# A change to a kernel

A Trainium2 kernel in Tile. Each change is traced through the code before it is run; then its result is given, and at the end why.

## The kernel

This version passes the check below.

~~~python
import itertools
from contextlib import ExitStack
import concourse.bass as bass
import concourse.tile as tile
from concourse import mybir
from concourse.masks import make_identity, make_upper_triangular
from concourse._compat import with_exitstack
FP = mybir.dt.float32
AF = mybir.ActivationFunctionType
ALU = mybir.AluOpType
AX = mybir.AxisListType
PSUM = bass.MemoryType.PSUM
P = 128
EPS = 1e-5
HD = 16
HS = 32
HPG = P // HS
TOP = 2
I32 = mybir.dt.int32
U32 = mybir.dt.uint32
BF = mybir.dt.bfloat16
@with_exitstack
def kernel_body(
    ctx: ExitStack,
    tc: tile.TileContext,
    x: bass.AP,
    ctxT: bass.AP,
    gates: bass.AP,
    wq: bass.AP,
    bq: bass.AP,
    wk: bass.AP,
    bk: bass.AP,
    wv: bass.AP,
    bv: bass.AP,
    w1: bass.AP,
    b1: bass.AP,
    w2: bass.AP,
    b2: bass.AP,
    wgT: bass.AP,
    wuT: bass.AP,
    wdT: bass.AP,
    wrT: bass.AP,
    rb: bass.AP,
    sel: bass.AP,
    order: bass.AP,
    out: bass.AP,
):
    nc = tc.nc
    B, D, M = ctxT.shape
    NT, H = x.shape
    S = NT // B
    NTB = S // P
    G = wq.shape[1] // P
    NG = B * G
    NH = G * HPG
    KC = D // 2
    NKT = -(-M // P)
    NCH = 4
    CH = -(-M // NCH)
    chunks = [(c * CH, min(CH, M - c * CH)) for c in range(NCH)]
    NW = M // S
    assert S == NTB * P and NW * S < M and M - NW * S <= P and NTB * NW + 1 == NKT
    ktiles = [(t * P, min(P, M - t * P)) for t in range(NKT)]
    NE = wgT.shape[0]
    NR = NE - 1
    I = wgT.shape[2]
    NI = I // P
    NF = w1.shape[1] // P
    SCALE = 1.0 / HD**0.5
    const = ctx.enter_context(tc.tile_pool(name="const", bufs=1))
    resid = ctx.enter_context(tc.tile_pool(name="resid", bufs=1))
    ident = const.tile([P, P], FP, name="ident")
    make_identity(nc, ident)
    xs = []
    for b in range(B):
        xb = resid.tile([P, NTB, H], FP, name=f"xb{b}")
        xs.append(xb)
    def load_x(b):
        nc.sync.dma_start(
            out=xs[b], in_=x[b * S : (b + 1) * S, :].rearrange("(t p) h -> p t h", p=P)
        )
    x2T = resid.tile([P, 2, NT], FP, name="x2T")
    TILES = (TOP * NT + NR * (P - 1)) // P
    rows_x = tc.dram_tile([NT, H], FP, name="rows_x")
    rows_y = tc.dram_tile([TOP * NT, H], FP, name="rows_y")
    lgt = resid.tile([P, NT // P, NR], FP, name="lgt")
    def load_expert(e, w):
        nc.sync.dma_start(
            out=w[:, 0:2, :], in_=wgT[e].rearrange("(c p) i -> p c i", p=P)
        )
        nc.sync.dma_start(
            out=w[:, 2:4, :], in_=wuT[e].rearrange("(c p) i -> p c i", p=P)
        )
        nc.sync.dma_start(
            out=w[:, 4:6, :].rearrange("p c (k h) -> p (c k) h", h=H),
            in_=wdT[e].rearrange("(c p) h -> p c h", p=P),
        )
    gt = const.tile([P, 2], FP, name="gt")
    bq_t = const.tile([P, G], FP, name="bq_t")
    b1_t = const.tile([P, NF], FP, name="b1_t")
    rb_t = const.tile([P, NR], FP, name="rb_t")
    ord_t = const.tile([P, NR], FP, name="ord_t")
    wr_t = const.tile([P, 2, NR], FP, name="wr_t")
    w_sh = resid.tile([P, 6, I], FP, name="w_sh")
    last = ExitStack()
    p2 = last.enter_context(tc.tile_pool(name="p2", bufs=2))
    p1 = last.enter_context(tc.tile_pool(name="p1", bufs=1))
    w1_t = p1.tile([P, 2, NF * P], FP, name="w1_t")
    w2_t = p1.tile([P, NF, H], FP, name="w2_t")
    b2_t = p1.tile([P, H], FP, name="b2_t")
    xattn = ExitStack()
    sp2 = xattn.enter_context(tc.tile_pool(name="sp2", bufs=2, side="right"))
    sp1 = xattn.enter_context(tc.tile_pool(name="sp1", bufs=1, side="right"))
    esp = xattn.enter_context(tc.tile_pool(name="esp", bufs=10, side="right"))
    wq_t = sp1.tile([P, 2, G * P], FP, name="wq_t")
    wq_d = sp1.tile([P, 2, NH * HD], FP, name="wq_d")
    bq_d = sp1.tile([P, 2], FP, name="bq_d")
    wk_t = sp1.tile([KC + 1, 2, NH * HD], FP, name="wk_t")
    wv_t = sp1.tile([KC + 1, 2, G * P], FP, name="wv_t")
    ps_ms = ctx.enter_context(tc.tile_pool(name="ps_ms", bufs=1, space=PSUM))
    ps_av = ctx.enter_context(tc.tile_pool(name="ps_av", bufs=1, space=PSUM))
    ps_sc = xattn.enter_context(tc.tile_pool(name="ps_sc", bufs=3, space=PSUM))
    ps_mx = xattn.enter_context(tc.tile_pool(name="ps_mx", bufs=3, space=PSUM))
    ctx_t = sp1.tile([KC + 1, 2, M], FP, name="ctx_t")
    nc.vector.memset(ctx_t[KC : KC + 1, 1, :], 1.0)
    ks = [sp1.tile([P, M], FP, name=f"ks_{n}") for n in range(3)]
    qs = [sp1.tile([P, S], FP, name=f"qs_{n}") for n in range(2)]
    vs = [sp1.tile([P, NH, HS], FP, name=f"vs_{n}") for n in range(NKT + 2)]
    neg = sp1.tile([P, NTB, HPG, HS], FP, name="neg")
    for t in ks:
        nc.gpsimd.memset(t, 1.0)
    nc.gpsimd.memset(neg, 0.0)
    for n, t in enumerate(vs):
        engine = nc.gpsimd if n % 2 else nc.vector
        engine.memset(t[:, :, HD:], 1.0)
    def load_ctx(b, parts=((0, M),)):
        for o, n in parts:
            nc.sync.dma_start(
                out=ctx_t[:KC, :, o : o + n],
                in_=ctxT[b].rearrange("(c p) m -> p c m", p=KC)[:, :, o : o + n],
            )
    wk_slots = p1.tile([P, NF, S], FP, tag="hid", name="wk_slots")[: KC + 1, :2, :]
    def first_loads():
        nc.scalar.dma_start(out=wk_slots[:KC], in_=wk.rearrange("(c p) n -> p c n", p=KC))
        nc.sync.dma_start(
            out=wk_slots[KC : KC + 1, 1, :].rearrange("o (g p) -> o g p", p=P),
            in_=bk.rearrange("(o p) g -> o g p", o=1),
        )
        load_ctx(0, chunks[:2])
        load_x(0)
        load_ctx(0, chunks[2:])
        nc.sync.dma_start(out=wq_t, in_=wq.rearrange("(c p) n -> p c n", p=P))
        nc.scalar.dma_start(out=bq_t, in_=bq)
        nc.scalar.dma_start(out=gt, in_=gates.partition_broadcast(P))
        nc.scalar.dma_start(
            out=wv_t[KC : KC + 1, 1, :], in_=bv.rearrange("(o n) -> o n", o=1)
        )
        nc.sync.dma_start(out=wv_t[:KC], in_=wv.rearrange("(c p) n -> p c n", p=KC))
    def other_loads():
        for n in range(2):
            nc.sync.dma_start(
                out=bq_d[n * HPG * HD : (n + 1) * HPG * HD, :],
                in_=bq.rearrange("(j r) (h g) -> g j r h", r=HS, g=2)[n, :, :HD, :],
            )
        for b in range(1, B):
            load_x(b)
        for h in range(NH):
            nc.sync.dma_start(
                out=w1_t[h * HD % P : h * HD % P + HD, h * HD // P, :],
                in_=w1[h * HS : h * HS + HD, :],
            )
        nc.sync.dma_start(out=b1_t, in_=b1)
        nc.sync.dma_start(out=w2_t, in_=w2.rearrange("(c p) n -> p c n", p=P))
        nc.sync.dma_start(out=b2_t, in_=b2.partition_broadcast(P))
        nc.sync.dma_start(out=rb_t, in_=rb.partition_broadcast(P))
        nc.sync.dma_start(out=ord_t, in_=order.partition_broadcast(P))
        nc.sync.dma_start(out=wr_t, in_=wrT.rearrange("(c p) e -> p c e", p=P))
    tg = const.tile([P, 2], FP, name="tg")
    def ln_stats(mv, t, src):
        st = p2.tile([P, 6], FP, tag="bnst")
        nc.vector.bn_stats(st, src)
        nc.vector.bn_aggr(mv[:, t, :], st)
    mv1 = const.tile([P, NT // P, 2], FP, name="mv1")
    rstd1 = const.tile([P, NT // P], FP, name="rstd1")
    mv2 = const.tile([P, NT // P, 2], FP, name="mv2")
    rstd2 = const.tile([P, NT // P], FP, name="rstd2")
    xnT, qT, qA, mxs = {}, {}, {}, {}
    qd, kd, hid, oR, oS, oT, toks, ys = {}, {}, {}, {}, {}, {}, {}, {}
    def side():
        return ps_ms.tile([P, S], FP, tag="ms", name="ms")
    def rows(b):
        return slice(b * NTB, (b + 1) * NTB)
    def stats1(b, t):
        ln_stats(mv1, b * NTB + t, xs[b][:, t, :])
    def rstd_of(b, mv, rstd, engine):
        var = p2.tile([P, NTB], FP, tag="var")
        nc.vector.tensor_scalar(var, mv[:, rows(b), 1], EPS, None, ALU.add)
        first = p2.tile([P, NTB], I32, tag="first")
        nc.vector.tensor_scalar(first, var.bitcast(I32), 1, None, ALU.arith_shift_right)
        nc.vector.tensor_scalar(first, first, -1.0, float(0x5F3759DF), ALU.mult, ALU.add)
        y = first.bitcast(FP)
        engine.tensor_scalar(var, var, -0.5, None, ALU.mult)
        for n in range(3):
            sq = p2.tile([P, NTB], FP, tag="sq")
            engine.tensor_tensor(sq, y, y, ALU.mult)
            engine.tensor_tensor(sq, sq, var, ALU.mult)
            to = rstd[:, rows(b)]
            if engine is nc.vector:
                engine.scalar_tensor_tensor(to, sq, 1.5, y, ALU.add, ALU.mult)
            else:
                engine.tensor_scalar(sq, sq, 1.5, None, ALU.add)
                engine.tensor_tensor(to, y, sq, ALU.mult)
            y = to
    xn = {}
    def apply(b, mv, rstd, engine):
        xn[b] = p2.tile([P, NTB, H], FP, tag="xn", name=f"xn_{b}")
        for t in range(NTB):
            tt = b * NTB + t
            engine.tensor_scalar(
                xn[b][:, t, :],
                xs[b][:, t, :],
                mv[:, tt, 0:1],
                rstd[:, tt : tt + 1],
                ALU.subtract,
                ALU.mult,
            )
    def turned(b, c, dst, ps):
        ps = side() if ps is None else ps
        for t in range(NTB):
            nc.tensor.transpose(
                ps[:, t * P : (t + 1) * P], xn[b][:, t, c * P : (c + 1) * P], ident
            )
        nc.scalar.copy(dst, ps)
    def make_xnT(b, c, ps=None):
        if c == 0:
            xnT[b] = sp1.tile([P, 2, S], FP, tag="xnT", name=f"xnT_{b}")
        turned(b, c, xnT[b][:, c, :], ps)
    def half_of(h):
        return slice(0, S) if h is None else slice(h * S // 2, (h + 1) * S // 2)
    def home_of(i):
        qT[i] = qs[i % 2]
        mxs[i] = sp2.tile([P, NTB, HPG, NCH], FP, tag="mxs", name=f"mxs_{i}")
    def first_q(i, ps=None):
        home_of(i)
        ps = side() if ps is None else ps
        for c in range(2):
            nc.tensor.matmul(
                ps,
                lhsT=wq_t[:, c, i * P : (i + 1) * P],
                rhs=xnT[0][:, c, :],
                start=(c == 0),
                stop=(c == 1),
            )
        nc.scalar.activation(qT[i], ps, AF.Identity, bias=bq_t[:, i : i + 1])
    def make_q(b, h2, h):
        ps = side()
        n = half_of(h)
        for c in range(2):
            nc.tensor.matmul(
                ps[:, n],
                lhsT=wq_d[:, c, h2 * P : (h2 + 1) * P],
                rhs=xnT[b][:, c, n],
                start=(c == 0),
                stop=(c == 1),
            )
        if not h:
            qd[b, h2] = sp1.tile([P, S], FP, tag="qd", name=f"qd_{b}_{h2}")
        nc.scalar.activation(
            qd[b, h2][:, n], ps[:, n], AF.Identity, bias=bq_d[:, h2 : h2 + 1]
        )
    def spread_q(i):
        b, g = divmod(i, G)
        home_of(i)
        for j in range(HPG):
            r = (g % 2 * HPG + j) * HD
            nc.sync.dma_start(
                out=qT[i][j * HS : j * HS + HD, :], in_=qd[b, g // 2][r : r + HD, :]
            )
    def make_k(b, h2, part, ps=None):
        if part == 0:
            kd[b, h2] = sp1.tile([P, M], FP, tag="kd", bufs=2, name=f"kd_{b}_{h2}")
        o, n = chunks[part]
        ps = side() if ps is None else ps
        for c in range(2):
            r = slice(0, KC + c)
            nc.tensor.matmul(
                ps[:, :n],
                lhsT=wk_t[r, c, h2 * P : (h2 + 1) * P],
                rhs=ctx_t[r, c, o : o + n],
                start=(c == 0),
                stop=(c == 1),
            )
        nc.scalar.copy(kd[b, h2][:, o : o + n], ps[:, :n])
    def spread(i, queues=(nc.sync,)):
        b, g = divmod(i, G)
        for j in range(HPG):
            r = (g % 2 * HPG + j) * HD
            queues[j % len(queues)].dma_start(
                out=ks[i % 3][j * HS : j * HS + HD, :], in_=kd[b, g // 2][r : r + HD, :]
            )
    def v_of(b, kt):
        return vs[(b * NKT + kt) % (NKT + 2)]
    def make_v(b, kt):
        o, n = ktiles[kt]
        ps = side()
        heads = wv_t.rearrange("p c (h d) -> p c h d", d=HS)
        for c in range(2):
            r = slice(0, KC + c)
            nc.tensor.matmul(
                ps[:n, : NH * HD],
                lhsT=ctx_t[r, c, o : o + n],
                rhs=heads[r, c, :, :HD],
                start=(c == 0),
                stop=(c == 1),
            )
        nc.scalar.copy(
            v_of(b, kt)[:n, :, :HD],
            ps[:n, : NH * HD].rearrange("p (h d) -> p h d", d=HD),
        )
    def slot_of(j):
        return slice(j * HS, (j + 1) * HS)
    REST = M - NW * S
    def maximum(i, u, j, ps, n=0):
        last = u == NTB * NW
        qb, c = (n, NW) if last else divmod(u, NW)
        nc.tensor.matmul(
            ps[:, n * REST : (n + 1) * REST] if last else ps,
            lhsT=qT[i][slot_of(j), qb * P : (qb + 1) * P],
            rhs=ks[i % 3][slot_of(j), c * S : min(c * S + S, M)],
            start=True,
            stop=True,
        )
    def reduce_max(i, u, j, ps):
        if u < NTB * NW:
            qb, c = divmod(u, NW)
            nc.vector.tensor_reduce(mxs[i][:, qb, j, c : c + 1], ps, AX.X, ALU.max)
        else:
            nc.vector.tensor_reduce(
                mxs[i][:, :, j, NW : NW + 1].rearrange("p t o -> p (t o)"),
                ps[:, : NTB * REST].rearrange("p (t k) -> p t k", k=REST),
                AX.X,
                ALU.max,
            )
    def run(burst):
        made = []
        for first, then, at, j, pool, tag in burst:
            made.append(pool.tile([P, S], FP, tag=tag, name=tag))
            first(*at, j, made[-1])
        for n in range(1, NTB):
            for (first, then, at, j, pool, tag), ps in zip(burst, made):
                if first is maximum and at[1] == NTB * NW:
                    first(*at, j, ps, n)
        return [lambda b=b, ps=ps: b[1](*b[2], b[3], ps) for b, ps in zip(burst, made)]
    def negate(i):
        nc.vector.tensor_reduce(
            neg[:, :, :, HD : HD + 1].rearrange("p t j o -> p (t j o)"),
            mxs[i].rearrange("p t j c -> p (t j) c"),
            AX.X,
            ALU.max,
            negate=True,
        )
    negT = {}
    def turn_neg(i):
        negT[i] = side()
        for t in range(NTB):
            nc.tensor.transpose(
                negT[i][:, t * P : (t + 1) * P],
                neg[:, t].rearrange("p j d -> p (j d)"),
                ident,
            )
    def qA_add(i):
        qA[i] = sp2.tile([P, S], FP, tag="qA", name=f"qA_{i}")
        nc.vector.tensor_tensor(qA[i], qT[i], negT[i], ALU.add)
    def score(i, kt, j, ps):
        o, n = ktiles[kt]
        r = slot_of(j)
        nc.tensor.matmul(
            ps[:n, :], lhsT=ks[i % 3][r, o : o + n], rhs=qA[i][r, :], start=True, stop=True
        )
    es, avs = {}, {}
    def exponent(i, kt, j, ps):
        n = ktiles[kt][1]
        es[(i * NKT + kt) % 2, j] = esp.tile([P, S], FP, tag="es", name="es")
        nc.scalar.activation(es[(i * NKT + kt) % 2, j][:n], ps[:n], AF.Exp, scale=SCALE)
    av = {}
    def add_values(i, kt, h=None):
        b, g = divmod(i, G)
        if kt == 0:
            av[i] = ps_av.tile([P, S], FP, tag="av", name=f"av_{i}")
        n = ktiles[kt][1]
        cols = half_of(h)
        for j in range(HPG):
            nc.tensor.matmul(
                av[i][j * HS : (j + 1) * HS, cols],
                lhsT=v_of(b, kt)[:n, g * HPG + j, :],
                rhs=es[(i * NKT + kt) % 2, j][:n, cols],
                start=(kt == 0),
                stop=(kt == NKT - 1 and h != 0),
            )
        if kt == NKT - 1 and h != 0:
            avs[i] = p2.tile([P, S], FP, tag="avs", name=f"avs_{i}")
            nc.vector.tensor_copy(avs[i], av[i])
    def collect(i):
        b, g = divmod(i, G)
        if g % 2 == 0:
            oR[b] = p1.tile([P, S], FP, tag="oR", name=f"oR_{i}")
            oS[b] = p1.tile([P, S], FP, tag="oS", name=f"oS_{i}")
        for j in range(HPG):
            r = (g % 2 * HPG + j) * HD
            for n, to in enumerate((oR[b], oS[b])):
                o = j * HS + n * HD
                nc.sync.dma_start(out=to[r : r + HD, :], in_=avs[i][o : o + HD, :])
    LOTS = 8
    def divide(b, h2, t):
        if h2 == t == 0:
            oT[b] = p1.tile([P, 2, S], FP, tag="oT", name=f"oT_{b}")
        n = slice(t * S // LOTS, (t + 1) * S // LOTS)
        nc.vector.reciprocal(oS[b][:, n], oS[b][:, n])
        nc.vector.tensor_tensor(oT[b][:, h2, n], oR[b][:, n], oS[b][:, n], ALU.mult)
    def normalize(i):
        b, g = divmod(i, G)
        if g == 2:
            toks[b] = p1.tile([P, NTB, P], FP, tag="oS", name=f"toks_{b}")
        ps = side()
        for t in range(NTB):
            nc.tensor.transpose(
                ps[:, t * P : (t + 1) * P], avs[i][:, t * P : (t + 1) * P], ident
            )
        heads = ps.rearrange("p (t j d) -> p t j d", j=HPG, d=HS)
        rec = p2.tile([P, NTB, HPG, 1], FP, tag="rec")
        nc.vector.reciprocal(
            rec.rearrange("p t j o -> p t (j o)"),
            heads[:, :, :, HD : HD + 1].rearrange("p t j o -> p t (j o)"),
        )
        nc.vector.tensor_tensor(
            toks[b].rearrange("p t (h d) -> p t h d", d=HD)[
                :, :, g % 2 * HPG : (g % 2 + 1) * HPG, :
            ],
            heads[:, :, :, :HD],
            rec.to_broadcast([P, NTB, HPG, HD]),
            ALU.mult,
        )
    def make_oT(b):
        ps = side()
        for t in range(NTB):
            nc.tensor.transpose(ps[:, t * P : (t + 1) * P], toks[b][:, t, :], ident)
        nc.scalar.copy(oT[b][:, 1, :], ps)
    def mlp_in(b, f, h=None):
        if f == 0 and not h:
            hid[b] = p1.tile([P, NF, S], FP, tag="hid", name=f"hid_{b}")
        ps = side()
        n = half_of(h)
        for c in range(2):
            nc.tensor.matmul(
                ps[:, n],
                lhsT=w1_t[:, c, f * P : (f + 1) * P],
                rhs=oT[b][:, c, n],
                start=(c == 0),
                stop=(c == 1),
            )
        nc.scalar.activation(hid[b][:, f, n], ps[:, n], AF.Relu, bias=b1_t[:, f : f + 1])
    def mlp_out(b, t, h=None):
        ps = side()
        n = slice(0, H) if h is None else slice(h * H // 2, (h + 1) * H // 2)
        for f in range(NF):
            nc.tensor.matmul(
                ps[:, n],
                lhsT=hid[b][:, f, t * P : (t + 1) * P],
                rhs=w2_t[:, f, n],
                start=(f == 0),
                stop=(f == NF - 1),
            )
        if not h:
            ys[b, t] = p2.tile([P, H], FP, tag="y", name=f"y_{b}_{t}")
        nc.vector.tensor_tensor(ys[b, t][:, n], ps[:, n], b2_t[:, n], ALU.add)
    def residual(b, t):
        xt = xs[b][:, t, :]
        nc.vector.scalar_tensor_tensor(xt, ys[b, t], tg[:, 0:1], xt, ALU.mult, ALU.add)
        ln_stats(mv2, b * NTB + t, xt)
    def route(b, part):
        if part == 0:
            nc.sync.dma_start(
                out=rows_x[b * S : (b + 1) * S, :].rearrange("(t p) h -> p t h", p=P),
                in_=xn[b],
            )
        if part < 2:
            turned(b, part, x2T[:, part, b * S : (b + 1) * S], None)
            return
        ts = range(NTB // 2 * (part - 2), NTB // 2 * (part - 1))
        ps = side().rearrange("p (t e) -> p t e", t=NTB)[:, : len(ts), :NR]
        for n, t in enumerate(ts):
            tt = b * NTB + t
            for c in range(2):
                nc.tensor.matmul(
                    ps[:, n, :],
                    lhsT=x2T[:, c, tt * P : (tt + 1) * P],
                    rhs=wr_t[:, c, :],
                    start=(c == 0),
                    stop=(c == 1),
                )
        nc.vector.tensor_tensor(
            lgt[:, b * NTB + ts[0] : b * NTB + ts[-1] + 1, :],
            ps,
            rb_t.unsqueeze(1).to_broadcast([P, len(ts), NR]),
            ALU.add,
        )
    LAST = NG * NKT - 1
    late = {s: [] for s in range(-2, LAST + 1)}
    large = set()
    def put(where, i, kt, work, *args):
        if where is late and work not in (spread, spread_q, collect, divide, load_ctx, load_expert, stats1, rstd_of, apply, residual):
            large.add(i * NKT + kt)
        where[i * NKT + kt].append(lambda: work(*args))
    def put_all(i, kts, pieces):
        for kt, piece in zip(kts, pieces, strict=True):
            put(late, i, kt, *piece)
    for b in range(B):
        i = b * G
        nb = b + 1 if b + 1 < B else None
        for g in range(G):
            if i + g:
                put(late, i + g, *((1, normalize) if i + g == NG - 1 else (0, collect)), i + g - 1)
        if b:
            put_all(i, range(NCH), [(make_k, b, 1, part) for part in range(NCH)])
            put(late, i, NCH - 1, spread, i + 2)
            put_all(i, range(2, 2 + LOTS), [(divide, b - 1, 1, t) for t in range(LOTS)])
        put_all(i, (4, 5), [(make_q, b, 1, h) for h in range(2)])
        put(late, i, 5, spread_q, i + 2)
        put(late, i + 1, 0, spread, i + 3)
        put(late, i + 1, 2, spread_q, i + 3)
        if b:
            mlp = [(mlp_in, b - 1, n % NF, n // NF) for n in range(2 * NF)]
            put_all(i, (7, 8, 9, 10, 12), mlp[: NF + 1])
            put_all(i + 1, (0, 1, 2), mlp[NF + 1 :])
            for n in range(2 * NTB):
                put(late, i + 1, 3 + n, mlp_out, b - 1, n // 2, n % 2)
                if n % 2:
                    put(late, i + 1, 4 + n, residual, b - 1, n // 2)
            put(late, i + 1, 11, rstd_of, b - 1, mv2, rstd2, nc.gpsimd)
            put(late, i + 1, 11, apply, b - 1, mv2, rstd2, nc.gpsimd)
            put_all(i + 2, (8, 9, 10, 12), [(route, b - 1, n) for n in range(4)])
        put_all(i + 2, range(2, 2 + LOTS), [(divide, b, 0, t) for t in range(LOTS)])
        if nb:
            put(late, i, 4, load_ctx, nb)
            for t in range(NTB):
                put(late, i, 6 + t, stats1, nb, t)
            put(late, i + 1, 3, rstd_of, nb, mv1, rstd1, nc.gpsimd)
            put(late, i + 1, 3, apply, nb, mv1, rstd1, nc.gpsimd)
            if not b:
                put(late, i + 1, 8, load_expert, 0, w_sh)
            put_all(i + 2, range(NCH), [(make_k, nb, 0, part) for part in range(NCH)])
            put(late, i + 2, NCH - 1, spread, i + 4)
            put_all(i + 2, (4, 5), [(make_xnT, nb, c) for c in range(2)])
            put_all(i + 2, (6, 7), [(make_q, nb, 0, h) for h in range(2)])
            put(late, i + 2, 7, spread_q, i + 4)
            put(late, i + 3, 0, spread, i + 5)
            put(late, i + 3, 2, spread_q, i + 5)
            vals = [(make_v, nb, kt) for kt in range(NKT)]
            put_all(i + 1, (12,), vals[:1])
            put_all(i + 3, [kt for kt in range(NKT) if kt != NKT - 2], vals[1:])
    for kt in range(NKT - NCH, NKT):
        put(late, 0, kt - (NKT - NCH) - 2, make_v, 0, kt)
    def step(s):
        scores = divmod(s + 1, NKT) if 0 <= s + 1 <= LAST else None
        mi, u = divmod(s + 2, NKT)
        maxima = (mi + 1, u) if mi + 1 < NG else None
        turning = u == 0 and mi < NG
        halves = maxima and s > 0 and s % NKT and s not in large
        if turning:
            negate(mi)
        for half in range(2):
            burst = []
            for n in range(2):
                if scores and not maxima and not half:
                    burst.append((score, exponent, scores, 2 * n, ps_sc, "sc"))
                    burst.append((score, exponent, scores, 2 * n + 1, ps_mx, "mx"))
                if scores and maxima:
                    burst.append((score, exponent, scores, 2 * half + n, ps_sc, "sc"))
                if maxima:
                    burst.append((maximum, reduce_max, maxima, 2 - 2 * half + n, ps_mx, "mx"))
            empty = run(burst)
            if half and turning:
                qA_add(mi)
            for bank in empty:
                bank()
            if not half:
                if s >= 0:
                    add_values(*divmod(s, NKT), 0 if halves else None)
                if turning:
                    turn_neg(mi)
        if halves:
            add_values(*divmod(s, NKT), 1)
        for work in late[s]:
            work()
    with tc.manual_schedule(
        engines={
            mybir.EngineType.PE,
            mybir.EngineType.Activation,
            mybir.EngineType.DVE,
            mybir.EngineType.SP,
        }
    ):
        first_loads()
        for c in range(2):
            r = slice(0, KC + c)
            nc.scalar.copy(
                wk_t[r, c, :].rearrange("p (h d) -> p h d", d=HD),
                wk_slots[r, c, :].rearrange("p (h d) -> p h d", d=HS)[:, :, :HD],
            )
        for t in range(NTB):
            stats1(0, t)
        rstd_of(0, mv1, rstd1, nc.vector)
        apply(0, mv1, rstd1, nc.vector)
        for part in range(NCH):
            pool, tag = (ps_mx, "mx") if part == NCH - 1 else (ps_sc, "sc")
            make_k(0, 0, part, ps=pool.tile([P, S], FP, tag=tag, name="k0"))
        spread(0, (nc.sync, nc.scalar, nc.sync, nc.sync))
        make_k(0, 1, 0)
        for c in range(2):
            make_xnT(0, c, ps_mx.tile([P, S], FP, tag="mx", name="xnT0"))
        first_q(0, ps_sc.tile([P, S], FP, tag="sc", name="q0"))
        spread(1)
        for u in range(NKT):
            banks = [(ps_mx, "mx") if j % 2 else (ps_sc, "sc") for j in range(HPG)]
            for bank in run([(maximum, reduce_max, (0, u), j, *banks[j]) for j in range(HPG)]):
                bank()
            if u == 0:
                first_q(1)
            elif u < NCH:
                make_k(0, 1, u)
            else:
                make_v(0, u - NCH)
            if u == NCH:
                spread(2)
                other_loads()
                nc.scalar.activation(tg, gt, AF.Tanh)
                for c in range(2):
                    nc.scalar.copy(
                        wq_d[:, c, :].rearrange("p (h d) -> p h d", d=HD),
                        wq_t[:, c, :].rearrange("p (h d) -> p h d", d=HS)[:, :, :HD],
                    )
        for s in range(-2, LAST + 1):
            step(s)
    xattn.close()
    w_pool = ctx.enter_context(tc.tile_pool(name="w_pool", bufs=1, side="right"))
    up_pool = ctx.enter_context(tc.tile_pool(name="up_pool", bufs=2, side="right"))
    ps_g = ctx.enter_context(tc.tile_pool(name="ps_g", bufs=2, space=PSUM))
    ps_u = ctx.enter_context(tc.tile_pool(name="ps_u", bufs=2, space=PSUM))
    ps_o = ctx.enter_context(tc.tile_pool(name="ps_o", bufs=2, space=PSUM))
    w_all = w_pool.tile([P, NR, 6, I], FP, name="w_all")
    for e in range(NR):
        load_expert(e + 1, w_all[:, e])
    wd_sh = w_sh[:, 4:6, :].rearrange("p c (k h) -> p (c k) h", h=H)
    def shared_pieces(b):
        hT, gp = {}, {}
        def half(f, ps, off):
            for c in range(2):
                nc.tensor.matmul(
                    ps,
                    lhsT=w_sh[:, off + c, f * P : (f + 1) * P],
                    rhs=x2T[:, c, b * S : (b + 1) * S],
                    start=(c == 0),
                    stop=(c == 1),
                )
        def gate(f):
            gp[f] = ps_g.tile([P, S], FP, tag="g", name="gp")
            half(f, gp[f], 0)
        def up(f):
            ps = ps_u.tile([P, S], FP, tag="u", name="up")
            half(f, ps, 2)
            sg = up_pool.tile([P, S], FP, tag="sg")
            nc.scalar.activation(sg, gp[f], AF.Silu)
            hT[f] = up_pool.tile([P, S], FP, tag="hT", name=f"hT_{b}_{f}", bufs=6)
            nc.vector.tensor_tensor(hT[f], sg, ps, ALU.mult)
        def down(t):
            op = ps_o.tile([P, H], FP, tag="o", name="op")
            for f in range(NI):
                nc.tensor.matmul(
                    op,
                    lhsT=hT[f][:, t * P : (t + 1) * P],
                    rhs=wd_sh[:, f, :],
                    start=(f == 0),
                    stop=(f == NI - 1),
                )
            xt = xs[b][:, t, :]
            nc.vector.scalar_tensor_tensor(xt, op, tg[:, 1:2], xt, ALU.mult, ALU.add)
        for f in range(NI):
            yield lambda: gate(f)
            yield lambda: up(f)
        for t in range(NTB):
            yield lambda: down(t)
    shared = (piece for b in range(B) for piece in shared_pieces(b))
    def fill(n):
        for _ in range(n):
            next(shared)()
    with tc.manual_schedule(engines={mybir.EngineType.PE}):
        normalize(NG - 1)
        fill(1)
        make_oT(B - 1)
        fill(1)
        for f in range(NF):
            fill(1)
            mlp_in(B - 1, f)
        for t in range(NTB):
            fill(1)
            mlp_out(B - 1, t)
            residual(B - 1, t)
        rstd_of(B - 1, mv2, rstd2, nc.vector)
        apply(B - 1, mv2, rstd2, nc.vector)
        fill(2)
        for part in range(4):
            if part < 3:
                fill(1)
            route(B - 1, part)
    last.close()
    moe = ctx.enter_context(tc.tile_pool(name="moe", bufs=1, reuse_waits="tile"))
    work = ctx.enter_context(tc.tile_pool(name="work", bufs=2, reuse_waits="tile"))
    NTT = NT // P
    NJ = TOP * NTT
    shp = [P, NTT, NR]
    triu = moe.tile([P, P], FP, name="triu")
    make_upper_triangular(nc, triu, 1.0, diag=False)
    ones = moe.tile([P, P], FP, name="ones")
    nc.gpsimd.memset(ones, 1.0)
    steps_i = moe.tile([P, P], I32, name="steps_i")
    nc.gpsimd.iota(steps_i, pattern=[[1, P]], base=0, channel_multiplier=0)
    steps = moe.tile([P, P], FP, name="steps")
    nc.vector.tensor_copy(steps, steps_i)
    pair_i = moe.tile([P, NJ, 2], I32, name="pair_i")
    nc.gpsimd.iota(pair_i[:, :, 0], pattern=[[1, NJ]], base=-NJ, channel_multiplier=0)
    nc.gpsimd.iota(pair_i[:, :, 1], pattern=[[0, NJ]], base=0, channel_multiplier=1)
    pair = moe.tile([P, NJ, 2], BF, name="pair")
    nc.vector.tensor_copy(pair, pair_i)
    xg = [moe.tile([P, H], FP, name=f"xg_{n}") for n in range(4)]
    for t in xg:
        nc.gpsimd.memset(t, 0.0)
    prob = moe.tile(shp, FP, name="prob")
    picks = [moe.tile(shp, FP, name=f"pick{k}") for k in range(TOP)]
    cws = [moe.tile([P, NTT], FP, name=f"cw{k}") for k in range(TOP)]
    tile_e = moe.tile([1, TILES], I32, name="tile_e")
    tiles_used = moe.tile([1, 1], I32, name="tiles_used")
    place = moe.tile([P, NJ], FP, name="place")
    at_tile = moe.tile([P, NJ], FP, name="at_tile")
    at_row = moe.tile([P, NJ], FP, name="at_row")
    dest = moe.tile([P, TILES], U32, name="dest")
    token = moe.tile([P, TILES], U32, name="token")
    hits = moe.tile(shp, FP, name="hits")
    both = moe.tile(shp, FP, name="both")
    def choose():
        ordb = ord_t.unsqueeze(1).to_broadcast(shp)
        nc.scalar.activation(prob, lgt, AF.Sigmoid)
        left = moe.tile(shp, FP, name="left")
        top = moe.tile([P, NTT, 1], FP, name="top")
        top2 = top.rearrange("p t o -> p (t o)")
        def first_best(dst, src):
            nc.vector.tensor_reduce(top2, src, AX.X, ALU.max)
            nc.vector.tensor_tensor(hits, src, top.to_broadcast(shp), ALU.is_equal)
            nc.vector.tensor_tensor(hits, hits, ordb, ALU.mult)
            nc.vector.tensor_reduce(top2, hits, AX.X, ALU.max)
            nc.vector.tensor_tensor(dst, ordb, top.to_broadcast(shp), ALU.is_equal)
        first_best(picks[0], prob)
        nc.vector.scalar_tensor_tensor(left, picks[0], -2.0, prob, ALU.mult, ALU.add)
        first_best(picks[1], left)
        nc.vector.tensor_tensor(both, picks[0], picks[1], ALU.add)
    def find_places():
        flat = both.rearrange("p t e -> p (t e)")
        before = ps_ms.tile([P, S], FP, tag="ms", name="before")[:, : NTT * NR]
        nc.tensor.matmul(before, lhsT=triu, rhs=flat, start=True, stop=True)
        total = ps_av.tile([P, S], FP, tag="av", name="total")[:, : NTT * NR]
        nc.tensor.matmul(total, lhsT=ones, rhs=flat, start=True, stop=True)
        tot = moe.tile(shp, FP, name="tot")
        nc.vector.tensor_copy(tot.rearrange("p t e -> p (t e)"), total)
        acc = [moe.tile(shp, FP, name=f"acc{k}") for k in range(2)]
        src, d, k = tot, 1, 0
        while d < NTT:
            dst = acc[k]
            nc.vector.tensor_copy(dst[:, :d, :], src[:, :d, :])
            nc.vector.tensor_tensor(
                dst[:, d:, :], src[:, d:, :], src[:, : NTT - d, :], ALU.add
            )
            src, d, k = dst, 2 * d, 1 - k
        count = src[:, NTT - 1, :]
        wide = [P, NR, NTT]
        full = moe.tile(wide, FP, name="full")
        marks = moe.tile([P, NTT], FP, name="marks")
        nc.vector.tensor_scalar(marks, steps[:, :NTT], float(P), None, ALU.mult)
        nc.vector.tensor_tensor(
            full,
            count.unsqueeze(2).to_broadcast(wide),
            marks.unsqueeze(1).to_broadcast(wide),
            ALU.is_gt,
        )
        used = moe.tile([P, NR], FP, name="used")
        nc.vector.tensor_reduce(used, full, AX.X, ALU.add)
        ends = [moe.tile([P, NR], FP, name=f"ends{k}") for k in range(2)]
        end, d, k = used, 1, 0
        while d < NR:
            dst = ends[k]
            nc.vector.tensor_copy(dst[:, :d], end[:, :d])
            nc.vector.tensor_tensor(dst[:, d:], end[:, d:], end[:, : NR - d], ALU.add)
            end, d, k = dst, 2 * d, 1 - k
        base = moe.tile([P, NR], FP, name="base")
        nc.vector.tensor_tensor(base, end, used, ALU.subtract)
        nc.vector.tensor_scalar(base, base, float(P), None, ALU.mult)
        row = moe.tile(shp, FP, name="row")
        nc.vector.tensor_tensor(row, src, tot, ALU.subtract)
        nc.vector.tensor_tensor(
            row, row, before.rearrange("p (t e) -> p t e", e=NR), ALU.add
        )
        nc.vector.tensor_tensor(
            row, row, base.unsqueeze(1).to_broadcast(shp), ALU.add
        )
        for k in range(TOP):
            nc.vector.tensor_tensor(hits, picks[k], row, ALU.mult)
            nc.vector.tensor_reduce(
                place[:, k * NTT : (k + 1) * NTT], hits, AX.X, ALU.add
            )
        nc.vector.tensor_scalar(
            at_tile, place, 1.0 / P, -(P - 1) / (2.0 * P), ALU.mult, ALU.add
        )
        nc.vector.tensor_scalar(at_tile, at_tile, 1.5 * 2.0**23, None, ALU.add)
        nc.vector.tensor_scalar(at_tile, at_tile, -1.5 * 2.0**23, None, ALU.add)
        nc.vector.scalar_tensor_tensor(
            at_row, at_tile, -float(P), place, ALU.mult, ALU.add
        )
        owner = [1, TILES, NR]
        past = moe.tile(owner, FP, name="past")
        nc.vector.tensor_tensor(
            past,
            end[0:1].unsqueeze(1).to_broadcast(owner),
            steps[0:1, :TILES].unsqueeze(2).to_broadcast(owner),
            ALU.is_le,
        )
        te = moe.tile([1, TILES], FP, name="te")
        nc.vector.tensor_reduce(te, past, AX.X, ALU.add)
        nc.vector.tensor_scalar(tile_e, te, float(NR - 1), None, ALU.min)
        nc.vector.tensor_copy(tiles_used, end[0:1, NR - 1 : NR])
    PART = 8
    whose = {}
    def invert(part):
        js = slice(part * PART, (part + 1) * PART)
        if part == 0:
            whose[0] = ps_av.tile([P, S], FP, tag="av", name="whose")[:, : 2 * TILES]
        rows_of = [P, PART, P]
        tiles_of = [P, PART, TILES]
        both_of = [P, PART, 2, TILES]
        in_row = work.tile(rows_of, BF, tag="in_row", bufs=3, name="in_row")
        nc.vector.tensor_tensor(
            in_row,
            at_row[:, js].unsqueeze(2).to_broadcast(rows_of),
            steps.unsqueeze(1).to_broadcast(rows_of),
            ALU.is_equal,
        )
        in_tile = work.tile(tiles_of, BF, tag="in_tile", name="in_tile")
        nc.vector.tensor_tensor(
            in_tile,
            at_tile[:, js].unsqueeze(2).to_broadcast(tiles_of),
            steps[:, :TILES].unsqueeze(1).to_broadcast(tiles_of),
            ALU.is_equal,
        )
        values = work.tile(both_of, BF, tag="values", name="values")
        nc.vector.tensor_tensor(
            values,
            in_tile.unsqueeze(2).to_broadcast(both_of),
            pair[:, js].unsqueeze(3).to_broadcast(both_of),
            ALU.mult,
        )
        for j in range(PART):
            at = part * PART + j
            nc.tensor.matmul(
                whose[0],
                lhsT=in_row[:, j, :],
                rhs=values[:, j].rearrange("p k t -> p (k t)"),
                start=(at == 0),
                stop=(at == NJ - 1),
            )
    def addresses():
        d = moe.tile([P, TILES], FP, name="dest_f")
        nc.vector.tensor_scalar(d, whose[0][:, :TILES], float(P), float(NJ * P), ALU.mult, ALU.add)
        nc.vector.tensor_tensor(d, d, whose[0][:, TILES:], ALU.add)
        nc.vector.tensor_copy(dest, d)
        second = moe.tile([P, TILES], FP, name="second")
        nc.vector.tensor_scalar(second, d, float(NT), None, ALU.is_ge)
        nc.vector.scalar_tensor_tensor(d, second, -float(NT), d, ALU.mult, ALU.add)
        nc.vector.tensor_copy(token, d)
    def weights():
        for k in range(TOP):
            nc.vector.tensor_tensor(hits, picks[k], prob, ALU.mult)
            nc.vector.tensor_reduce(cws[k], hits, AX.X, ALU.add)
            nc.vector.tensor_scalar(cws[k], cws[k], tg[:, 1:2], None, ALU.mult)
    w_flat = w_all.rearrange("p e c i -> p (e c i)")
    owners = {}
    xT = {}
    hid2 = {}
    hT2 = {}
    def fetch(i):
        if i < TILES:
            nc.gpsimd.indirect_dma_start(
                out=xg[i % 4],
                out_offset=None,
                in_=rows_x,
                in_offset=bass.IndirectOffsetOnAxis(ap=token[:, i : i + 1], axis=0),
                bounds_check=NT - 1,
                oob_is_err=False,
            )
    def take(i):
        ps = ps_ms.tile([P, S], FP, tag="ms", name="tx")[:, :H].rearrange(
            "p (c n) -> p c n", n=P
        )
        for c in range(2):
            nc.tensor.transpose(ps[:, c, :], xg[i % 4][:, c * P : (c + 1) * P], ident)
        xT[i] = work.tile([P, 2, P], FP, tag="xT", name=f"xT_{i}")
        nc.scalar.copy(xT[i], ps)
    def half(i, ps, off):
        for c in range(2):
            nc.tensor.matmul(
                ps,
                lhsT=xT[i][:, c, :],
                rhs=w_flat[:, bass.ds(owners[i] + (off + c) * I, I)],
                start=(c == 0),
                stop=(c == 1),
            )
    def turn(i):
        ps = ps_av.tile([P, S], FP, tag="av", name="th").rearrange("p (f n) -> p f n", n=P)
        for f in range(NI):
            nc.tensor.transpose(ps[:, f, :], hid2[i][:, f * P : (f + 1) * P], ident)
        hT2[i] = work.tile([P, NI, P], FP, tag="hT2", name=f"hT2_{i}")
        nc.scalar.copy(hT2[i], ps)
    def give(i):
        ps = ps_o.tile([P, H], FP, tag="o", name="y_ps")
        for f in range(NI):
            nc.tensor.matmul(
                ps,
                lhsT=hT2[i][:, f, :],
                rhs=w_flat[:, bass.ds(owners[i] + 4 * I + f * H, H)],
                start=(f == 0),
                stop=(f == NI - 1),
            )
        y = work.tile([P, H], FP, tag="y", bufs=3)
        nc.vector.tensor_copy(y, ps)
        ins = nc.gpsimd.indirect_dma_start(
            out=rows_y,
            out_offset=bass.IndirectOffsetOnAxis(ap=dest[:, i : i + 1], axis=0),
            in_=y,
            in_offset=None,
            bounds_check=TOP * NT - 1,
            oob_is_err=False,
        )
        tc.declare_no_dep(ins.ins, group="results", reason="the rows of different pairs differ")
        tc.add_to_no_dep_group("results", ins.ins)
    def own(i):
        e = nc.tensor.value_load(tile_e[0:1, i : i + 1], min_val=0, max_val=NR - 1)
        owners[i] = nc.tensor.snap(e * (6 * I))
    def run_tiles(first, end):
        for i in range(first, end):
            own(i)
            gp = ps_g.tile([P, I], FP, tag="g", name="gp")
            half(i, gp, 0)
            if i > first:
                turn(i - 1)
            up = ps_u.tile([P, I], FP, tag="u", name="up")
            half(i, up, 2)
            sg = work.tile([P, I], FP, tag="sg")
            nc.scalar.activation(sg, gp, AF.Silu)
            hid2[i] = work.tile([P, I], FP, tag="hid2", name=f"hid2_{i}")
            nc.vector.tensor_tensor(hid2[i], sg, up, ALU.mult)
            if i + 1 < end:
                take(i + 1)
            fetch(i + 3)
            if i > first:
                give(i - 1)
            if i == SURE - 2:
                n_used.append(nc.values_load(tiles_used, min_val=0, max_val=TILES))
    n_used = []
    SURE = TOP * NT // P + NR // 2 - 1
    with tc.manual_schedule(engines={mybir.EngineType.PE, mybir.EngineType.Pool}):
        choose()
        fill(5)
        find_places()
        fill(6)
        for part in range(NJ // PART):
            invert(part)
            fill(1)
        addresses()
        for i in range(3):
            fetch(i)
        weights()
        fill(3)
        take(0)
        run_tiles(0, SURE)
        fill(2)
        turn(SURE - 1)
        fill(1)
        give(SURE - 1)
    with tc.If(n_used[0] > SURE):
        with tc.manual_schedule(engines={mybir.EngineType.PE, mybir.EngineType.Pool}):
            take(SURE)
            run_tiles(SURE, TILES)
            turn(TILES - 1)
            give(TILES - 1)
    with tc.manual_schedule(
        engines={mybir.EngineType.PE, mybir.EngineType.DVE, mybir.EngineType.Pool}
    ):
        yk = {}
        for b in range(B):
            for k in range(TOP):
                yk[b, k] = w_all[:, TOP * b + k, 0:2, :].rearrange(
                    "p c (k h) -> p (c k) h", h=H
                )
                r = k * NT + b * S
                nc.sync.dma_start(
                    out=yk[b, k],
                    in_=rows_y[r : r + S, :].rearrange("(t p) h -> p t h", p=P),
                )
        def store(b, t):
            r = b * S + (t - 1) * P
            nc.sync.dma_start(
                out=out[r : r + 2 * P, :].rearrange("(t p) h -> p t h", p=P),
                in_=xs[b][:, t - 1 : t + 1, :],
            )
        def weight(b, t, k):
            return cws[k][:, b * NTB + t : b * NTB + t + 1]
        def add(b, t, k):
            xt = xs[b][:, t, :]
            nc.vector.scalar_tensor_tensor(
                xt, yk[b, k][:, t, :], weight(b, t, k), xt, ALU.mult, ALU.add
            )
            if t % 2 and k == TOP - 1:
                store(b, t)
        adds = iter([(b, t, k) for b in range(B) for t in range(NTB) for k in range(TOP)])
        def adding(n):
            for at in itertools.islice(adds, n):
                add(*at)
        fill(4)
        adding(6)
        fill(2)
        adding(7)
        fill(2)
        adding(4)
        for t in range(NTB):
            fill(1)
            adding(3)
        adding(B * NTB * TOP)
def _laid_out(inputs):
    import numpy as np
    f = np.float32
    a = {k: np.asarray(v) for k, v in inputs.items()}
    nh = a["L0_xattn_Wq"].shape[1] // HD
    n = nh * HS
    def slots(w, fill=0.0):
        w = w.reshape(-1, nh, HD)
        s = np.zeros((w.shape[0], nh, HS), f)
        s[:, :, :HD] = w
        s[:, :, HD] = fill
        return s.reshape(-1, n)
    def columns(v):
        return v.reshape(-1, P).T
    sel = np.zeros((P, P), f)
    for r in range(0, P, HS):
        sel[r + HD, r : r + HS] = 1.0
    w1 = a["L0_xattn_W1"]
    w1s = np.zeros((nh, HS, w1.shape[1]), f)
    w1s[:, :HD] = w1.reshape(nh, HD, -1)
    nr = a["L0_ffn_Wr"].shape[0]
    def experts(shared, routed):
        return np.concatenate([a[shared][None], a[routed]]).transpose(0, 2, 1)
    return {
        "x": a["x"].reshape(-1, a["x"].shape[-1]),
        "ctxT": a["ctx_768"].transpose(0, 2, 1),
        "gates": np.concatenate([a["g_xattn"], a["g_ffn"]]),
        "wq": slots(a["L0_xattn_Wq"]),
        "bq": columns(slots(a["L0_xattn_bq"])),
        "wk": slots(a["L0_xattn_Wk"]),
        "bk": columns(slots(a["L0_xattn_bk"], 1.0)),
        "wv": slots(a["L0_xattn_Wv"]),
        "bv": slots(a["L0_xattn_bv"], 1.0).reshape(-1),
        "w1": w1s.reshape(n, -1),
        "b1": columns(a["L0_xattn_b1"]),
        "w2": a["L0_xattn_W2"],
        "b2": a["L0_xattn_b2"],
        "wgT": experts("L0_ffn_Wg_s", "L0_ffn_Wg"),
        "wuT": experts("L0_ffn_Wu_s", "L0_ffn_Wu"),
        "wdT": experts("L0_ffn_Wd_s", "L0_ffn_Wd"),
        "wrT": a["L0_ffn_Wr"].T,
        "rb": a["L0_ffn_rb"],
        "sel": sel,
        "order": np.arange(nr, 0, -1).astype(f),
    }
def kernel(**inputs):
    import numpy as np
    import concourse.bacc as bacc
    from concourse.bass_utils import run_bass_kernel_spmd
    nc = bacc.Bacc("TRN2", target_bir_lowering=False, num_devices=1)
    arrays, args = {}, []
    for name, v in _laid_out(inputs).items():
        v = np.ascontiguousarray(v)
        arrays[f"in_{name}"] = v
        args.append(
            nc.dram_tensor(f"in_{name}", v.shape, mybir.dt.from_np(v.dtype), kind="ExternalInput").ap()
        )
    shape = np.asarray(inputs["x"]).shape
    flat = (shape[0] * shape[1], shape[2])
    args.append(nc.dram_tensor("out", flat, FP, kind="ExternalOutput").ap())
    with tile.TileContext(nc) as tc:
        kernel_body(tc, *args)
    r = run_bass_kernel_spmd(nc, [arrays], core_ids=[0])
    return r.results[0]["out"].reshape(shape)
~~~

## The check

Each version is built for the chip and then run in the instruction-level simulator with its race detector on. The run must end, and the outputs must be finite and agree with the reference within bounds. A version can fail by a data race, a semaphore race, a deadlock, NaN or inf, wrong values, a read of memory that it has not written, or a refusal by the build. The simulator fills memory that was never written with NaN and refuses most reads of bytes that still belong to an earlier tile. Tile gives a tile its slot at its first write; tiles of one tag take their slots in the order in which the code first writes them, while other ready work may be reordered; a deadlock over slots is found when the kernel is built. The race detector takes semaphore waits and drains, with what follows from them, as order. Queue order serves between TensorE's matmuls and transposes, except in the row-tile case below; on another engine it does not order a compute instruction's write after an earlier compute instruction's read, whatever the distance. It also counts as data races, when nothing orders them, two engines on one PSUM bank and 32-partition quadrant, reads included; two matmuls from different row tiles of one tiling mode into one bank and quadrant; and two Pool instructions in which different Q7 cores both read or both write the same 16 partitions, the cores being counted from each operand's start partition. A wait on an engine's compute instruction covers its earlier compute instructions. Most reads of SBUF or PSUM bytes last written under another tensor's name are refused, padding included.

## Change 1, to the kernel above

~~~diff
--- before.py
+++ after.py
@@ -670,7 +670,7 @@
             half(f, ps, 2)
             sg = up_pool.tile([P, S], FP, tag="sg")
             nc.scalar.activation(sg, gp[f], AF.Silu)
-            hT[f] = up_pool.tile([P, S], FP, tag="hT", name=f"hT_{b}_{f}", bufs=6)
+            hT[f] = up_pool.tile([P, S], FP, tag="hT", name=f"hT_{b}_{f}", bufs=5)
             nc.vector.tensor_tensor(hT[f], sg, ps, ALU.mult)
         def down(t):
             op = ps_o.tile([P, H], FP, tag="o", name="op")
@@ -731,6 +731,7 @@
     nc.gpsimd.iota(pair_i[:, :, 1], pattern=[[0, NJ]], base=0, channel_multiplier=1)
     pair = moe.tile([P, NJ, 2], BF, name="pair")
     nc.vector.tensor_copy(pair, pair_i)
+    held = [moe.tile([P, 4, I], FP, name=f"held_{n}") for n in range(2)]
     xg = [moe.tile([P, H], FP, name=f"xg_{n}") for n in range(4)]
     for t in xg:
         nc.gpsimd.memset(t, 0.0)
@@ -844,7 +845,7 @@
         rows_of = [P, PART, P]
         tiles_of = [P, PART, TILES]
         both_of = [P, PART, 2, TILES]
-        in_row = work.tile(rows_of, BF, tag="in_row", bufs=3, name="in_row")
+        in_row = work.tile(rows_of, BF, tag="in_row", name="in_row")
         nc.vector.tensor_tensor(
             in_row,
             at_row[:, js].unsqueeze(2).to_broadcast(rows_of),
@@ -891,7 +892,6 @@
     w_flat = w_all.rearrange("p e c i -> p (e c i)")
     owners = {}
     xT = {}
-    hid2 = {}
     hT2 = {}
     def fetch(i):
         if i < TILES:
@@ -911,27 +911,32 @@
             nc.tensor.transpose(ps[:, c, :], xg[i % 4][:, c * P : (c + 1) * P], ident)
         xT[i] = work.tile([P, 2, P], FP, tag="xT", name=f"xT_{i}")
         nc.scalar.copy(xT[i], ps)
+    def hold(i):
+        if i < TILES:
+            flat = held[i % 2].rearrange("p c i -> p (c i)")
+            for engine, copy, o in (
+                (nc.vector, nc.vector.tensor_copy, 0),
+                (nc.scalar, nc.scalar.copy, 2 * I),
+            ):
+                e = engine.value_load(tile_e[0:1, i : i + 1], min_val=0, max_val=NR - 1)
+                at = engine.snap(e * (6 * I))
+                copy(flat[:, o : o + 2 * I], w_flat[:, bass.ds(at + o, 2 * I)])
     def half(i, ps, off):
-        for c in range(2):
-            nc.tensor.matmul(
-                ps,
-                lhsT=xT[i][:, c, :],
-                rhs=w_flat[:, bass.ds(owners[i] + (off + c) * I, I)],
-                start=(c == 0),
-                stop=(c == 1),
-            )
-    def turn(i):
-        ps = ps_av.tile([P, S], FP, tag="av", name="th").rearrange("p (f n) -> p f n", n=P)
         for f in range(NI):
-            nc.tensor.transpose(ps[:, f, :], hid2[i][:, f * P : (f + 1) * P], ident)
-        hT2[i] = work.tile([P, NI, P], FP, tag="hT2", name=f"hT2_{i}")
-        nc.scalar.copy(hT2[i], ps)
+            for c in range(2):
+                nc.tensor.matmul(
+                    ps[:, f * P : (f + 1) * P],
+                    lhsT=held[i % 2][:, off + c, f * P : (f + 1) * P],
+                    rhs=xT[i][:, c, :],
+                    start=(c == 0),
+                    stop=(c == 1),
+                )
     def give(i):
         ps = ps_o.tile([P, H], FP, tag="o", name="y_ps")
         for f in range(NI):
             nc.tensor.matmul(
                 ps,
-                lhsT=hT2[i][:, f, :],
+                lhsT=hT2[i][:, f * P : (f + 1) * P],
                 rhs=w_flat[:, bass.ds(owners[i] + 4 * I + f * H, H)],
                 start=(f == 0),
                 stop=(f == NI - 1),
@@ -956,17 +961,16 @@
             own(i)
             gp = ps_g.tile([P, I], FP, tag="g", name="gp")
             half(i, gp, 0)
-            if i > first:
-                turn(i - 1)
             up = ps_u.tile([P, I], FP, tag="u", name="up")
             half(i, up, 2)
             sg = work.tile([P, I], FP, tag="sg")
             nc.scalar.activation(sg, gp, AF.Silu)
-            hid2[i] = work.tile([P, I], FP, tag="hid2", name=f"hid2_{i}")
-            nc.vector.tensor_tensor(hid2[i], sg, up, ALU.mult)
+            hT2[i] = work.tile([P, I], FP, tag="hT2", name=f"hT2_{i}")
+            nc.vector.tensor_tensor(hT2[i], sg, up, ALU.mult)
             if i + 1 < end:
                 take(i + 1)
             fetch(i + 3)
+            hold(i + 2)
             if i > first:
                 give(i - 1)
             if i == SURE - 2:
@@ -985,18 +989,24 @@
         for i in range(3):
             fetch(i)
         weights()
+    every = {
+        mybir.EngineType.PE,
+        mybir.EngineType.Activation,
+        mybir.EngineType.DVE,
+        mybir.EngineType.Pool,
+    }
+    with tc.manual_schedule(engines=every):
+        for i in range(2):
+            hold(i)
         fill(3)
         take(0)
         run_tiles(0, SURE)
-        fill(2)
-        turn(SURE - 1)
-        fill(1)
+        fill(3)
         give(SURE - 1)
     with tc.If(n_used[0] > SURE):
-        with tc.manual_schedule(engines={mybir.EngineType.PE, mybir.EngineType.Pool}):
+        with tc.manual_schedule(engines=every):
             take(SURE)
             run_tiles(SURE, TILES)
-            turn(TILES - 1)
             give(TILES - 1)
     with tc.manual_schedule(
         engines={mybir.EngineType.PE, mybir.EngineType.DVE, mybir.EngineType.Pool}
~~~

### Trace

1. Hunks in order.
   - `hT` goes from 6 to 5 slots in `up_pool`.
   - `held` adds two `[P, 4, I]` tiles to `moe`.
   - `in_row` drops from 3 to the pool's 2 slots.
   - `hid2` goes away.
   - `hold(i)` copies gate and up weights through a register offset, on DVE and ACT.
   - `half` swaps its operands. `turn` is gone.
   - `hT2` becomes `[P, I]`, written by DVE.
   - `run_tiles` gains `hold(i + 2)`.
   - A four-engine manual schedule starts at `hold(0)`, and `fill(2)`/`fill(1)` become `fill(3)`. The `If` uses the same engine set.

2. Dimensions.
   - `wk_slots` holds a `G * P` row in S, and the schedule names kt 12, so G=4, S=512, NTB=4, NKT=13. H=256.
   - `yk` views 2·I as NTB·H, giving I=512 and NI=4.
   - The fills sum to 40+NF+NJ/8. Filling 12·B pieces exactly with NJ=8B gives B=4, NF=4, so NT=2048, NTT=16, NJ=32.
   - `w_all` with NR=8 is consistent with `yk`, which needs entries 0..7. TILES=(4096+1016)//128=39 and SURE=32+4-1=35.
   - These sizes are inferred, since the inputs are not printed.

3. Does `hT` still fit with 5 slots? Batch 0 takes slots 0..3, and the four `down` pieces read them. Batch 1 takes slot 4 for f=0. Its f=1 needs slot 0, whose last reader is `down(3)` of batch 0, earlier in PE order. No instruction ahead of that reader needs the slot, so no cycle forms. In a middle batch the fifth slot likewise serves f=0 before the older four rotate.

4. `in_row` with 2 slots: part 2 needs part 0's slot, released by eight matmuls already issued in `invert(0)`. NJ//PART=4 parts run in order, so this only shortens the lookahead.

5. Space is near the limit, so it is added in bytes per partition, small tiles rounded to 32.
   - const: 512 for ident plus 640 for the rest = 1152.
   - resid: 16384 (xs) + 16384 (x2T) + 512 (lgt) + 12288 (w_sh) = 45568.
   - w_all: 8·6·512·4 = 98304.
   - up_pool: sg 4096 + hT 10240 = 14336.
   - moe, early tiles: triu, ones, steps_i and steps 2048, pairs 384, held 16384, xg 4096, prob and picks 1536, cws 128, tile_e and tiles_used 192, place/at_tile/at_row 384, dest and token 320, hits and both 1024. Subtotal 26496.
   - moe, inside functions: left and top 576, tot and acc 1536, full 512, marks/used/ends/base 192, row 512, past 1248, te 160, dest_f and second 320. Subtotal 5056, so moe is 31552.
   - work: in_row 4096, in_tile 1280, values 2496, xT 2048, hT2 4096, y 3072, sg 4096 = 21184.
   - Total 212096. The Trainium skill's SBUF page gives 224 KiB less a 16 KiB descriptor scratch, or 212992. That leaves 896 bytes. `p1` and `p2` are closed by `last.close()` before `moe` opens, and `xattn.close()` frees the right side earlier. It fits, narrowly; unseen builder constants could consume only that remainder.

6. Is `half` mathematically right? lhsT is `held[i % 2][:, off + c, f * P : (f + 1) * P]`: K = 128 rows of hidden chunk c, M = 128 intermediate columns. rhs is `xT[i][:, c, :]`, K by 128 tokens. The output is intermediate by token in columns f·128..f·128+127. `hT2` keeps that layout, and `give` uses chunk f as lhsT, giving token by H after contraction with down row chunk f. The removed transpose produced the same arrangement. `silu(g)*u` is elementwise, so layout does not affect it.

7. PSUM: f=0 runs c=0 start, c=1; then f=1's start clears bits over the whole 2 KiB bank. The skill's PSUM page says bits are cleared, not data, and f=0 already has both contributions. No two groups are open together. Each group writes 128 of 512 columns, so after f=3 the bank is full before Silu or the product reads it. `g`, `u`, `ms`, `av`, `o` keep separate tiles, 2+2+1+1+2=8 banks.

8. `hold` offsets: at = e·3072. DVE copies `[at, at+1024)`, the gate chunks; ACT copies `[at+1024, at+2048)`, the up chunks. With e=7 the end is 21504+2048=23552, below 24576. `load_expert` stores gate at 0:2 and up at 2:4, which matches `off` 0 and 2. Each engine loads and snaps its own register. `tile_e` is clamped by `ALU.min` with NR-1. Operands are SBUF fp32, legal on both engines.

9. Who writes `held` before each read?
   - Trip 0: `hold(0)` and `hold(1)` precede `run_tiles`; `half(0)` reads held[0], then `hold(2)` overwrites it after both halves in program order, so Tile sees a write after read and makes DVE and ACT wait for PE.
   - Trip 17 reads held[1] and then writes tile 19 there.
   - Trip 34 writes tile 36 into held[0], whose tile-34 content has been read. Tile 35 came from trip 33.
   - In the `If`, trip 35 reads held[1] and then holds 37; trip 36 holds 38; 37 and 38 write nothing because of `if i < TILES`.
   Ownership under the right name holds throughout, and if the branch is skipped the unused holds do no harm.

10. Could the new ACT and DVE orders deadlock? In trip i, ACT runs Silu, the xT copy, then the hold copy. DVE runs the product, the hold copy, then `y`. PE runs gate, up, the next take, then `give(i-1)`. The xT copy waits on transposes behind `half(i)`; the hold copies wait on `half(i)` only; `y` waits on `give(i-1)`, whose hT2 is from the previous trip. Every wait points backward in program order. hT2 with 2 slots: trip i+2 reuses the slot read by `give(i)`, issued in trip i+1. The xT slot for i+2 waits on `half(i)`, also earlier.

11. Removed waits: `turn` was PE reading `hid2`, then ACT copying. Now PE waits for the DVE product directly through `hT2`. The `av` tile `whose` is still read only by `addresses`, before the new block.

12. End section: `yk` DMAs overwrite `w_all`, now also read by DVE and ACT. Both accesses go through views of that tile, so Tile records them, including readers inside the `If`. `fill(3)` keeps the count of pieces. `own` still feeds `give`, and each `owners[i]` is made in its own section.

13. Weighing: no certain fault is found. The riskiest new access is the overwrite of `held[i % 2]` by `hold(i + 2)`, closed by its place after `half(i, up, 2)` with Tile's tracked dependency. The main residual risk is the 896-byte space margin, then register-offset reads on DVE and ACT. The forecast is a pass.

Verdict before the run: it passes the check (chance of passing: 82 in 100).

### Result

The version passed the check.

## Why change 1 passed

A near version was refused by the build:

~~~text
ValueError: Not enough space for pool "work" with 38.6875 kb per partition, max_allocated=0 in MemoryType.SB. There was 35.40625 kb per partition left
  Pool allocated at kernel.py:717
  line 1109, in kernel: kernel_body(tc, *args)
~~~

From that version to this one:

~~~diff
--- before.py
+++ after.py
@@ -671,5 +671,5 @@
             sg = up_pool.tile([P, S], FP, tag="sg")
             nc.scalar.activation(sg, gp[f], AF.Silu)
-            hT[f] = up_pool.tile([P, S], FP, tag="hT", name=f"hT_{b}_{f}", bufs=6)
+            hT[f] = up_pool.tile([P, S], FP, tag="hT", name=f"hT_{b}_{f}", bufs=5)
             nc.vector.tensor_tensor(hT[f], sg, ps, ALU.mult)
         def down(t):
@@ -732,4 +732,5 @@
     pair = moe.tile([P, NJ, 2], BF, name="pair")
     nc.vector.tensor_copy(pair, pair_i)
+    held = [moe.tile([P, 4, I], FP, name=f"held_{n}") for n in range(2)]
     xg = [moe.tile([P, H], FP, name=f"xg_{n}") for n in range(4)]
     for t in xg:
@@ -845,5 +846,5 @@
         tiles_of = [P, PART, TILES]
         both_of = [P, PART, 2, TILES]
-        in_row = work.tile(rows_of, BF, tag="in_row", bufs=3, name="in_row")
+        in_row = work.tile(rows_of, BF, tag="in_row", name="in_row")
         nc.vector.tensor_tensor(
             in_row,
@@ -892,5 +893,4 @@
     owners = {}
     xT = {}
-    held = {}
     hT2 = {}
     def fetch(i):
@@ -914,6 +914,5 @@
     def hold(i):
         if i < TILES:
-            held[i] = work.tile([P, 4, I], FP, tag="held", name=f"held_{i}")
-            flat = held[i].rearrange("p c i -> p (c i)")
+            flat = held[i % 2].rearrange("p c i -> p (c i)")
             for engine, copy, o in (
                 (nc.vector, nc.vector.tensor_copy, 0),
@@ -928,5 +927,5 @@
                 nc.tensor.matmul(
                     ps[:, f * P : (f + 1) * P],
-                    lhsT=held[i][:, off + c, f * P : (f + 1) * P],
+                    lhsT=held[i % 2][:, off + c, f * P : (f + 1) * P],
                     rhs=xT[i][:, c, :],
                     start=(c == 0),
@@ -990,7 +989,14 @@
         for i in range(3):
             fetch(i)
+        weights()
+    every = {
+        mybir.EngineType.PE,
+        mybir.EngineType.Activation,
+        mybir.EngineType.DVE,
+        mybir.EngineType.Pool,
+    }
+    with tc.manual_schedule(engines=every):
         for i in range(2):
             hold(i)
-        weights()
         fill(3)
         take(0)
@@ -999,5 +1005,5 @@
         give(SURE - 1)
     with tc.If(n_used[0] > SURE):
-        with tc.manual_schedule(engines={mybir.EngineType.PE, mybir.EngineType.Pool}):
+        with tc.manual_schedule(engines=every):
             take(SURE)
             run_tiles(SURE, TILES)
~~~

The easiest place to break was space. Two `[P, 4, I]` fp32 buffers add 2 × 8192 = 16384 bytes per partition.

The near version took them from `work` with `tag="held"` and kept six `hT` and three `in_row` slots. Its message asks for 38.6875 kb = 39616 bytes with 35.40625 kb = 36256 left, so it was 3360 short. The printed tiles reproduce that request: `in_row` 6144, `in_tile` 1280, `values` 2496, `xT` 2048, `hT2` 4096, `y` 3072, `sg` 4096, `held` 16384.

Moving `held` into `moe` gains nothing. The gain is `bufs=5` on `hT` (2048) and two `in_row` slots (2048), 4096 in all, leaving 736 bytes free. Either cut alone would leave the kernel 1312 short (not run).

The deciding rule, that a pool must fit in what is left, comes from the message.

Five `hT` slots suffice because four `down` pieces of a batch precede the next batch's reuse. The refilled weights stay right because `hold(i + 2)` follows `half(i, up, 2)`, and Tile orders the overwrite after those reads. The near build stopped at allocation, so it tests nothing of this.

On a chip. No chip run of this version is shown, and a pass in the simulator leaves that open.

The trace in hindsight. Step 5 decided it: its byte total fits, and its 21184 for `work` equals the message's 39616 less 16384 and 2048.

Step 5 is also the false step: "That leaves 896 bytes". The message gives 36256 − 16384 + 2048 = 21920 left for `work`, less 21184, so 736. The printed tiles do recount to 212096; the 160 bytes between are not explained by printed lines.

Step 2 inferred the sizes; the message's 39616 agrees with TILES=39 and I=512. Steps 3, 4, 9 and 10 recount correctly. The pass settles the doubts on space and, in the simulator only, those on register-offset reads.

To carry over. When a change adds large SBUF buffers near the limit, sum every pool in bytes, slot counts included, and check that each slot count cut to make room still lets the earlier readers finish first.
